# A change to a kernel

A Trainium2 kernel in raw Bass. Each change is traced through the code before it is run; then its result is given, and at the end why.

## The inputs

From the reference program:

~~~python
kernel_name = 'mk_flamingo_gated_d1_seqx_r8_f0e491'
~~~

The reference program's inputs, by name, type and shape:

~~~text
x: float32 [4, 256, 256]
ctx_512: float32 [4, 256, 64]
g_xattn: float32 [1]
g_ffn: float32 [1]
L0_xattn_q_norm_w: float32 [256]
L0_xattn_k_norm_w: float32 [64]
L0_xattn_w_out: float32 [256, 256]
L0_ffn_wq: float32 [256, 2048]
L0_ffn_bq: float32 [2048]
L0_ffn_wk: float32 [256, 2048]
L0_ffn_bk: float32 [2048]
L0_ffn_wv: float32 [256, 2048]
L0_ffn_bv: float32 [2048]
L0_ffn_wo: float32 [2048, 256]
L0_ffn_bo: float32 [256]
L0_ffn_ln1_w: float32 [256]
L0_ffn_ln1_b: float32 [256]
L0_ffn_ln2_w: float32 [256]
L0_ffn_ln2_b: float32 [256]
L0_ffn_w_gate: float32 [256, 4]
L0_ffn_we1: float32 [4, 256, 256]
L0_ffn_be1: float32 [4, 256]
L0_ffn_we2: float32 [4, 256, 256]
L0_ffn_be2: float32 [4, 256]
~~~

## The kernel

This version passes the check below. Parts that the changes do not touch are left out, as marked.

~~~python
from contextlib import ExitStack
import numpy as np
import concourse.bass as bass
from concourse import mybir
F32 = mybir.dt.float32
F32R = mybir.dt.float32r
BF16 = mybir.dt.bfloat16
I32 = mybir.dt.int32
U16 = mybir.dt.uint16
ALU = mybir.AluOpType
ACT = mybir.ActivationFunctionType
AX = mybir.AxisListType
P = 128
B, S, D = 4, 256, 256
NT = B * S // P
KT = D // P
# ... lines 17 to 21 left out
H, HD = 16, 128
NP = H // 2
U = 2 * B
NU = NP * U
LEAD = 6
E, I, IT = 4, 256, 2
NE = E * IT
WE_CUT = (KT * E * I + NE * D) // NP
# ... lines 30 to 32 left out
C_ID, C_MASK, C_XCOS, C_XSIN, C_RCOSQ, C_RSINQ, C_RCOSK, C_RSINK, C_TIE = 0, 128, 384, 416, 448, 704, 960, 1216, 1472
C_END = 1488
B_BQ, B_BK, B_L1W, B_L1B, B_L2W, B_L2B, B_BE1, B_END = 0, 16, 32, 34, 36, 38, 40, 48
R_QW, R_KW, R_BO, R_GX, R_GF, R_END = 0, 256, 320, 576, 577, 578
W_Q, W_K, W_V = 0, 1, 2
def build_kernel(nc, x, ctx_in, cst, cols, rows, bv, wqkv, wo, w_out_t, w_gate, be2, we, out):
    with ExitStack() as stack:
# ... lines 40 to 45 left out
        x_sb = sb("x_sb", [P, NT, D])
        ctx_sb = sb("ctx_sb", [P, NT, 64])
        cst_sb = sb("cst_sb", [P, C_END])
        bf_sb = sb("bf_sb", [P, 256], BF16)
        cols_sb = sb("cols_sb", [P, B_END])
        rows_sb = sb("rows_sb", [P, R_END])
        q_room = sb("q_room", [P, H * HD])
        bv_cols = sb("bv_cols", [P, H])
        bv_pair = sb("bv_pair", [P, 2, 2])
        w_out_sb = sb("w_out_sb", [P, KT, D])
        w_gate_sb = sb("w_gate_sb", [P, KT, 32])
        yacc = sb("yacc", [P, NT, D])
        hH = sb("hH", [P, KT, NT * P], F32R)
        hL = sb("hL", [P, KT, NT * P], F32R)
        mv = sb("mv", [P, NT, 2])
        bnst = sb("bnst", [P, NT, 6])
        small = sb("small", [P, 160])
        stg = sb("stg", [P, 3, KT, 256])
        stgo = sb("stgo", [P, 2, D])
        qk_parts = sb("qk_parts", [P, 2, 4 * KT * HD], F32R)
        wqkH = qk_parts[:, 0, :].rearrange("p (c k n) -> p c k n", c=4, k=KT)
        wqkL = qk_parts[:, 1, :].rearrange("p (c k n) -> p c k n", c=4, k=KT)
        wvH = sb("wvH", [P, KT, 256], F32R)
        wvL = sb("wvL", [P, KT, 256], F32R)
        woH = sb("woH", [P, 2, D], F32R)
# ... lines 71 to 78 stand in the diff
        sm = sb("sm", [P, 2, 384])
        nm = sb("nm", [P, 2, 2])
        rs = sb("rs", [P, 2, 2])
        probs = sb("probs", [P, 6, 512])
        PR = probs[:, 0:2, :]
        PTs = probs[:, 2:4, :]
        halves = sb("halves", [P, 2, 2, 384], U16)
# ... lines 86 to 92 left out
        we1H = weH[:, 0:2048].rearrange("p (k n) -> p k n", k=KT)
        we1L = weL[:, 0:2048].rearrange("p (k n) -> p k n", k=KT)
# ... lines 95 to 100 left out
        be2_rows = stg[:, 0:2, :, :].rearrange("p w k n -> p (w k n)").rearrange("p (e n) -> p e n", e=E)
        qn = sb("qn", [P, 2, D])
        kpack = V[:, :, :].rearrange("p t n -> p (t n)").bitcast(BF16).rearrange("p (n s d) -> p n s d", s=XS, d=XD)
        qpack = q_room[:, :].bitcast(BF16).rearrange("p (x t h s d) -> p x t h s d", x=2, t=2, h=8, s=XS)
        kT = yacc[:, :, :].rearrange("p t n -> p (t n)").bitcast(BF16).rearrange("p (b g n) -> p b g n", b=B, g=XG)
        qT = qk_room[:, :, :].rearrange("p a n -> p (a n)").bitcast(BF16).rearrange("p (x t h n) -> p x t h n", x=2, t=2, h=8)
        v_slots = room[:, 0:NT * XG * VP].rearrange("p (n d) -> p n d", d=VP)
# ... lines 108 to 112 left out
        onT = sb("onT", [P, KT, 2, P])
# ... lines 114 to 117 left out
        kf = yacc[:, 0:2, :].rearrange("p t n -> p (t n)").rearrange("p (t n) -> p t n", t=NT)
        kf2 = yacc[:, 2:4, :].rearrange("p t n -> p (t n)").rearrange("p (t n) -> p t n", t=NT)
        kr = yacc[:, 4:6, :].rearrange("p t n -> p (t n)").rearrange("p (t n) -> p t n", t=NT)
        nh = sb("nh", [P, 2, D])
        hT = sm[:, :, :].rearrange("p a n -> p (a n)")[:, 0:512].rearrange("p (k n) -> p k n", k=KT)
        bank = [ps(f"bank{n}") for n in range(8)]
        S_B = bank[0:2]
        PT_B = bank[2:4]
        O_B = bank[4:6]
# ... lines 127 to 136 stand in the diff
        s = {n: sem(n) for n in names.split()}
        def wait(eng, name, value):
            eng.wait_ge(s[name], value)
        x_v = x.rearrange("b (t p) d -> p (b t) d", p=P)
        ctx_v = ctx_in.rearrange("b (t p) d -> p (b t) d", p=P)
        out_v = out.rearrange("b (t p) d -> p (b t) d", p=P)
        def piece(k):
            g, j = divmod(k, 3)
# ... lines 145 to 148 left out
        for b in range(B):
            M6 += [("Q", b, 1, 0), ("Q", b, 1, 1)] + ([("OT", b - 1)] if b else [])
            M6 += [("Q", b + 1, 0, 0), ("Q", b + 1, 0, 1)] if b + 1 < B else []
            M7 += [("PJ", b), ("NT", b)]
        M6 += [("OT", B - 1)]
        m6 = {e: n for n, e in enumerate(M6)}
        m7 = {e: n for n, e in enumerate(M7)}
        NPX = XP * B
        def steps(eng, step, peeled=1):
            for j in range(U):
                step(0, j)
            with eng.Fori(1, NP - peeled) as i:
                for j in range(U):
                    step(i, j)
            for i in range(NP - peeled, NP):
                for j in range(U):
# ... lines 165 to 167 left out
        def unrolled_steps(step):
            for T in range(NU + 6):
                step(*divmod(T, U))
        def unit(i, j, lag):
            if not isinstance(i, int):
                return True
            return 0 <= U * i + j - lag < NU
        def chunk_at(j):
            return (j + LEAD) % 4, (j + LEAD) // 4 % 2
        def v_event(i, j):
            return j % 2 == 1 and (not isinstance(i, int) or (i < NP and 2 < B * i + (j + 3) // 2 < B * NP))
        def head_bias(j):
            return bv_pair[:, 0 if j >= 4 else 1, j % 2:j % 2 + 1]
        def value_bank(j):
            return bank[2 + j % 2]
        h2T = qk_room[:, :, :].rearrange("p a n -> p (a n)").rearrange("p (k n) -> p k n", k=KT)
        second_nh = (nh, on)
        def output_bank(m):
            return bank[5 if isinstance(m, int) and m == NU // 2 - 1 else 7]
        def first_bank(n):
            return bank[n]
        def out_bank(m, hf):
            return bank[(6, 2)[m % 2] + hf]
        bank_bf = [bank[n][:, :].bitcast(BF16) for n in (6, 7)]
        block = stack.enter_context(nc.Block())
        @block.sync
        def _(sp):
            for b in range(B):
                sp.dma_start(x_sb[:, 2 * b:2 * b + 2, :], x_v[:, 2 * b:2 * b + 2, :]).then_inc(s[f"d_x{b}"], 16)
                if b == 0:
                    sp.dma_start(cst_sb[:, 0:C_RCOSQ], cst[:, 0:C_RCOSQ]).then_inc(s["d_cst"], 16)
            sp.dma_start(cols_sb[:, :], cols).then_inc(s["d_cols"], 16)
            sp.dma_start(cst_sb[:, C_RCOSQ:C_END], cst[:, C_RCOSQ:C_END]).then_inc(s["d_rope"], 16)
            sp.dma_start(stg[:, :, :, :], wqkv[0]).then_inc(s["d_wqkv"], 16)
            sp.dma_start(stgo[:, :, :], wo[0]).then_inc(s["d_wo"], 16)
            sp.dma_start(w_out_sb[:, :, :], w_out_t).then_inc(s["d_wout"], 16)
            sp.dma_start(stge[:, :], we[0]).then_inc(s["d_we"], 16)
            sp.wait_ge(s["gate_zero"], 1)
            sp.dma_start(w_gate_sb[:, :, 0:E], w_gate).then_inc(s["d_small"], 16)
            sp.dma_start(bv_cols[:, :], bv.rearrange("o (h d) -> d (o h)", d=HD), allow_slow_non_contiguous=True).then_inc(s["d_bv"], 16)
            sp.wait_ge(s["wv_ready"], 1)
            sp.wait_ge(s["wqk_ready"], 4)
            sp.dma_start(stg[:, :, :, :], wqkv[1]).then_inc(s["d_wqkv"], 16)
            sp.wait_ge(s["wo_ready"], 1)
# ... lines 212 to 224 stand in the diff
                        sp.wait_ge(s["b_merge"], U * i + j - 4)
                    sp.dma_start_transpose(turned[:, (j - 1) % 4, :, :], halves[:, 1 - j % 2, :, :].rearrange("p h n -> p (h n)")).then_inc(s[f"d_pt{1 - j % 2}"], 16)
            unrolled_steps(step)
            sp.wait_ge(s["wqk_ready"], 4 * NP)
            sp.wait_ge(s["wv_ready"], NP)
            sp.dma_start(be2_rows, be2.rearrange("(o e) n -> o e n", o=1).to_broadcast([P, E, D])).then_inc(s["d_be"], 16)
            for b in range(B):
                sp.wait_ge(s["c_fin"], b + 1)
                sp.dma_start(out_v[:, 2 * b:2 * b + 2, :], yacc[:, 2 * b:2 * b + 2, :]).then_inc(s["d_out"], 16)
            sp.wait_ge(s["d_out"], 16 * B)
        @block.gpsimd
        def _(pool):
# ... lines 237 to 242 left out
            link(pool.memset(room[:, 0:NT * XG * VP], 0.0))
            pool.memset(v_slots[:, :, XD:XD + 1], 1.0).then_inc(s["va_ready"], 1)
            pool.wait_ge(s["d_rows"], 16)
            pool.wait_ge(s["d_cst"], 16)
# ... lines 247 to 265 left out
            def prep(b, X):
# ... lines 267 to 284 left out
                link(pool.tensor_tensor(r, f, part[:, :, 0, :], ALU.subtract))
                link(pool.tensor_copy(part[:, :, 3, :], r))
                link(pool.tensor_tensor(r, r, part[:, :, 3, :], ALU.subtract))
                pool.tensor_copy(part[:, :, 6, :], r).then_inc(s["q_parts"], 1)
                pool.wait_ge(s["q_parts"], 2 * b + X + 1)
            def low_qk(c, p):
                r, k = divmod(c, 2)
                col = B_BQ + 16 * k + 2 * p + r
                pool.tensor_copy(qk_bias[:, c:c + 1], cols_sb[:, bass.ds(col, 1)]).then_inc(s["wqk_bias"], 1)
                pool.wait_ge(s["wqk_half"], 4 * p + c + 1)
                pool.tensor_tensor(wqkL[:, c], stg[:, k, :, r * HD:(r + 1) * HD], wqkH[:, c].bitcast(F32),
                                   ALU.subtract).then_inc(s["wqk_ready"], 1)
            def low_v(p):
                pool.wait_ge(s["wv_half"], p + 1)
                pool.tensor_tensor(wvL[:, :, :], stg[:, W_V, :, :], wvH[:, :, :].bitcast(F32), ALU.subtract).then_inc(s["wv_ready"], 1)
            def low_o(p):
                pool.wait_ge(s["wo_half"], p + 1)
                pool.tensor_tensor(woL[:, :, :], stgo[:, :, :], woH[:, :, :].bitcast(F32), ALU.subtract).then_inc(s["wo_ready"], 1)
            prep(0, 0)
            prep(0, 1)
            pool.wait_ge(s["d_ctx"], 16)
# ... lines 306 to 315 left out
            pool.wait_ge(s["d_wqkv"], 16)
            pool.wait_ge(s["d_cols"], 16)
            for c in range(4):
                r, k = divmod(c, 2)
                pool.tensor_copy(wqkH[:, c], stg[:, k, :, r * HD:(r + 1) * HD]).then_inc(s["wqk_half"], 1)
                low_qk(c, 0)
            pool.tensor_copy(wvH[:, :, :], stg[:, W_V, :, :]).then_inc(s["wv_half"], 1)
            low_v(0)
            pool.wait_ge(s["d_wo"], 16)
            pool.tensor_copy(woH[:, :, :], stgo[:, :, :]).then_inc(s["wo_half"], 1)
            low_o(0)
            def hidden_low(b):
                if b < B - 1:
                    pool.wait_ge(s["hH_ready"], b + 1)
                else:
                    pool.wait_ge(s["hH_half"], 1)
# ... lines 332 to 345 stand in the diff
                pool.tensor_copy(bv_pair[:, slot, :], bv_cols[:, bass.ds(2 * i, 2)]).then_inc(s["bv_ready"], 1)
            def split(i, j):
                pool.wait_ge(s["b_norm"], U * i + j + 1)
                if unit(i, j, 2):
# ... lines 350 to 359 stand in the diff
                    if unit(i, j, 8):
                        pool.wait_ge(s["b_oL"], U * i - 4)
                    head_biases(i, 0)
                if j == 5 and not (isinstance(i, int) and i >= NP):
                    if unit(i, j, 8):
# ... lines 365 to 371 stand in the diff
                    low_o(i)
                if more and j == 4:
                    low_v(i + 1)
                if j == 7 and not (isinstance(i, int) and i >= NP):
                    pool.wait_ge(s["we_half"], i + 1)
                    cut = bass.ds(WE_CUT * i, WE_CUT)
                    pool.tensor_tensor(weL[:, cut], stge[:, :], weH[:, cut].bitcast(F32), ALU.subtract).then_inc(s["we_ready"], 1)
                if j == 5 and isinstance(i, int) and i == NP - 1:
# ... lines 380 to 386 stand in the diff
                cut = slice(256 * b, 256 * (b + 1))
                pool.tensor_tensor(hL[:, :, cut], h2T[:, :, cut], hH[:, :, cut].bitcast(F32), ALU.subtract).then_inc(s["c_h"], 1)
            def middle_low(n):
                pool.wait_ge(s["c_gH"], n + 1)
                pool.tensor_tensor(GL[:, (n // 2) % 2, n % 2, :], G[:, n % 2, :], GH[:, (n // 2) % 2, n % 2, :].bitcast(F32),
                                   ALU.subtract).then_inc(s["c_gL"], 1)
# ... lines 393 to 399 left out
        def _(act):
            act.dma_start(ctx_sb[:, :, :], ctx_v).then_inc(s["d_ctx"], 16)
            act.dma_start(rows_sb[:, :], rows.to_broadcast([P, R_END])).then_inc(s["d_rows"], 16)
            act.wait_ge(s["d_ctx"], 16)
            for t in range(NT):
                ins = act.activation(kf2[:, t, :], ctx_sb[:, t, :], ACT.Square, accum_out=small[:, 8 + t:9 + t])
                ins.then_inc(s["ssk_done"], 1)
            act.wait_ge(s["d_rows"], 16)
            act.activation(small[:, 96:98], rows_sb[:, R_GX:R_GX + 2], ACT.Tanh).then_inc(s["tanh_done"], 1)
            def q_evac(b, X, t):
                n = m6["Q", b, X, t]
                act.wait_ge(s["m6_pe"], n + 1)
                if b:
                    act.wait_ge(s["st_pe"], XP * (b - 1) + 6 * (X + 1))
                act.activation(qT[:, X, t, :, :].rearrange("p h n -> p (h n)"), bank_bf[0][:, :], ACT.Copy).then_inc(s["m6_free"], 1)
# ... lines 415 to 422 stand in the diff
                if m >= 2:
                    act.wait_ge(s["o_pe"], m - 1)
                act.activation(oT[:, m % 2, :], bank[4][:, 0:256], ACT.Copy).then_inc(s["oT_ready"], 1)
            def x_exp(p):
                m, z = divmod(p, 3)
                act.wait_ge(s["st_pe"], p + 1)
# ... lines 429 to 433 left out
            for p in range(NPX + VLAG):
                b, k = divmod(p, XP)
# ... lines 436 to 439 left out
                        o_evac(b - 1)
                    if k in (9, 10) and b + 1 < B:
                        q_evac(b + 1, 0, k - 9)
                if TLAG <= p < NPX + TLAG:
                    x_exp(p - TLAG)
                if k == 7 and b >= 2:
# ... lines 446 to 453 stand in the diff
                act.activation(hH[:, 0, cut], hT[:, 0, :], ACT.Copy).then_inc(s["hH_half"], 1)
                act.wait_ge(s["m7_free"], m7["NT", B - 1] + 1)
                act.activation(hH[:, 1, cut], hT[:, 1, :], ACT.Copy).then_inc(s["hH_ready"], 1)
# ... lines 457 to 466 stand in the diff
                more = not (isinstance(i, int) and i >= NP - 1)
                if unit(i, j, 3):
                    act.wait_ge(s[f"d_pt{1 - q}"], 16 * (4 * i + (j - 3) // 2 + 1))
                    if unit(i, j, 5):
                        act.wait_ge(s["b_pv"], T - 4)
                    act.activation(PTs[:, 1 - q, 0:384].bitcast(U16).rearrange("p (n h) -> p h n", h=2),
                                   turned[:, (j - 3) % 4, :, :].rearrange("p (h c) n -> p h (c n)", h=2), ACT.Copy).then_inc(s["b_merge"], 1)
                if unit(i, j, 0):
                    act.wait_ge(s["b_max"], T + 1)
                    if unit(i, j, 2):
                        act.wait_ge(s["b_split"], T - 1)
                    for t in range(2):
                        a, e = ((0, P), (P, 3 * P))[t]
                        ins = act.activation(PR[:, q, a:e], sm[:, q, a:e], ACT.Exp, bias=nm[:, q, t:t + 1], scale=-1.0,
                                             accum_out=rs[:, q, t:t + 1])
                        ins.then_inc(s["b_exp"], 1)
                if unit(i, j, 4):
                    if j % 8 in (0, 4):
                        act.wait_ge(s["bv_ready"], 2 * i + (1 if j == 4 else 0))
                    act.wait_ge(s["b_pv"], T - 3)
                    if unit(i, j, 8):
                        act.wait_ge(s["b_wo"], 4 * i + (j - 4) // 2 - 1)
                    act.activation(oH[:, ((j - 4) // 2) % 2, q, :], value_bank(j)[:, 0:256], ACT.Identity, bias=head_bias(j)).then_inc(s["b_oH"], 1)
                m = (j + 2) // 2
# ... lines 491 to 501 stand in the diff
                    act.activation(woH[:, :, :], stgo[:, :, :], ACT.Copy).then_inc(s["wo_half"], 1)
                if more and j == 4:
                    act.wait_ge(s["v_pe"], 4 * i + 4)
                    act.activation(wvH[:, :, :], stg[:, W_V, :, :], ACT.Copy).then_inc(s["wv_half"], 1)
                if j == 0 and not (isinstance(i, int) and (i == 0 or i >= NP)):
                    act.wait_ge(s["we_ready"], i)
                    act.dma_start(stge[:, :], we[bass.ds(i, 1)].rearrange("a p n -> (a p) n")).then_inc(s["d_we"], 16)
                if j == 7 and not (isinstance(i, int) and (i == 0 or i >= NP - 1)):
                    act.wait_ge(s["wo_ready"], i + 1)
                    act.dma_start(stgo[:, :, :], wo[bass.ds(i + 1, 1)].rearrange("a p w n -> (a p) w n")).then_inc(s["d_wo"], 16)
                if j == 6 and not (isinstance(i, int) and i >= NP):
                    act.wait_ge(s["d_we"], 16 * (i + 1))
                    act.activation(weH[:, bass.ds(WE_CUT * i, WE_CUT)], stge[:, :], ACT.Copy).then_inc(s["we_half"], 1)
                if j == 6 and not (isinstance(i, int) and i >= NP - 2):
                    act.wait_ge(s["wqk_ready"], 4 * (i + 2))
                    act.wait_ge(s["wv_ready"], i + 2)
                    act.dma_start(stg[:, :, :, :], wqkv[bass.ds(i + 2, 1)].rearrange("a p w k n -> (a p) w k n")).then_inc(s["d_wqkv"], 16)
            steps(act, step, 2)
            def hidden_high2(b):
                act.wait_ge(s["c_hT"], b + 1)
                act.activation(hH[:, :, 256 * b:256 * (b + 1)], h2T[:, :, 256 * b:256 * (b + 1)], ACT.Copy).then_inc(s["c_hH"], 1)
# ... lines 523 to 525 left out
            for n in range(2 * NE):
# ... lines 527 to 533 left out
                c, m = divmod(n, NE)
# ... lines 535 to 537 left out
                act.activation(G[:, n % 2, :], bank[n % 2][:, :], ACT.Gelu,
                               bias=cols_sb[:, B_BE1 + m:B_BE1 + m + 1]).then_inc(s["c_gelu"], 1)
# ... lines 540 to 542 left out
                act.activation(GH[:, (n // 2) % 2, n % 2, :], G[:, n % 2, :], ACT.Copy).then_inc(s["c_gH"], 1)
        @block.vector
        def _(dve):
# ... lines 546 to 562 left out
            dve.wait_ge(s["d_cst"], 16)
            dve.tensor_copy(ident_bf, ident)
            dve.tensor_scalar(mask_bf, cst_sb[:, C_MASK + P:C_MASK + 2 * P], -1.0, None, ALU.mult).then_inc(s["bf_ready"], 1)
            SM = lambda a, n: small[:, a:a + n]
            q_scale = lambda n: 32 + n if n < 2 else 54 + n
            def stats(first, last):
                for t in range(first, last):
                    if t % 2 == 0:
                        dve.wait_ge(s[f"d_x{t // 2}"], 16)
                    ins = dve.bn_stats(bnst[:, t, :], x_sb[:, t, :])
                link(ins)
                for t in range(first, last):
                    ins = dve.bn_aggr(mv[:, t, :], bnst[:, t, :])
                link(ins)
            stats(0, 2)
            dve.tensor_scalar(SM(16, 2), mv[:, 0:2, 1], 1.0 + EPS, EPS * EPS, ALU.mult, ALU.add)
            dve.wait_ge(s["ssk_done"], NT)
# ... lines 580 to 583 left out
            def norm_q(b):
                if b:
                    dve.wait_ge(s["q_parts"], 2 * b)
                for t in range(2):
                    n = 2 * b + t
                    ins = dve.tensor_scalar(qn[:, t, :], x_sb[:, n, :], mv[:, n, 0:1], small[:, q_scale(n):q_scale(n) + 1], ALU.subtract, ALU.mult)
                ins.then_inc(s["qn_ready"], 1)
            norm_q(0)
            link(dve.tensor_tensor(kr, ctx_sb[:, :, :], SM(34, 8).unsqueeze(2).to_broadcast([P, NT, 64]), ALU.mult))
# ... lines 593 to 605 left out
            link(dve.tensor_tensor(krv, kv, kpack[:, :, 0, :], ALU.subtract))
            link(dve.tensor_copy(kpack[:, :, 1, :], krv))
            link(dve.tensor_tensor(krv, krv, kpack[:, :, 1, :], ALU.subtract))
# ... lines 609 to 619 left out
            def k_out(b):
                dve.wait_ge(s["m7_pe"], m7["K", b] + 1)
                dve.tensor_copy(kT[:, b, :, :].rearrange("p g n -> p (g n)"), bank_bf[1][:, :]).then_inc(s["m7_free"], 1)
            k_out(0)
            pack(0, 0)
            stats(2, NT)
            k_out(1)
            link(dve.tensor_scalar(SM(48, 6), mv[:, 2:NT, 1], 1.0 + EPS, EPS * EPS, ALU.mult, ALU.add))
# ... lines 628 to 632 left out
            def norm_out(m):
                b, g = divmod(m, XG)
# ... lines 635 to 637 left out
                o = bank[5][:, 0:256].rearrange("p (t h d) -> p t h d", t=2, h=4)
# ... lines 639 to 644 left out
            def residual(b, phase):
                v, y, h, w = SM(112, 4), SM(116, 4), SM(120, 4), SM(136, 4)
                xb = x_sb[:, 2 * b:2 * b + 2, :]
                if phase == 0:
                    dve.wait_ge(s["m7_pe"], m7["PJ", b] + 1)
                    dve.wait_ge(s["tanh_done"], 1)
                    ins = dve.scalar_tensor_tensor(xb.rearrange("p t n -> p (t n)"), bank[7][:, :], small[:, 96:97],
                                                   xb.rearrange("p t n -> p (t n)"), ALU.mult, ALU.add)
                    ins.then_inc(s["m7_free"], 1)
                if phase == 1:
                    dve.wait_ge(s["m7_free"], m7["PJ", b] + 1)
                    for t in range(2):
                        ins = dve.bn_stats(bnst[:, t, :], x_sb[:, 2 * b + t, :])
                    link(ins)
                    for t in range(2):
                        ins = dve.bn_aggr(mv[:, 2 * b + t, :], bnst[:, t, :])
                    link(ins)
                if phase == 2:
                    dve.tensor_scalar(v[:, 0:2], mv[:, 2 * b:2 * b + 2, 1], EPS, None, ALU.add)
                    link(dve.tensor_scalar(v[:, 2:4], mv[:, 2 * b:2 * b + 2, 1], 1.0 + EPS, EPS * EPS, ALU.mult, ALU.add))
                    rsqrt_seed(v, y, h)
                if 3 <= phase <= 5:
                    rsqrt_step(h, y, w, 4)
                if phase == 5:
                    if b:
                        dve.wait_ge(s["m7_pe"], m7["NT", b - 1] + 1)
                    for t in range(2):
# ... lines 672 to 681 stand in the diff
                                            cols_sb[:, bias + k:bias + k + 1], ALU.mult, ALU.add)
                return ins
            def hidden_t(b):
                dve.wait_ge(s["m7_pe"], m7["NT", b] + 1)
                if b == 0:
                    dve.wait_ge(s["d_cols"], 16)
                else:
                    dve.wait_ge(s["h_ready"], b)
                ins = affine(b, hT, 7, B_L1W, B_L1B)
                ins.then_inc(s["m7_free"], 1)
                dve.wait_ge(s["m7_free"], m7["NT", b] + 1)
                dve.memset(small[:, 110:111], 0.0).then_inc(s["hT_ready"], 1)
            def x_max(p):
                b, k = divmod(p, XP)
                g, t, heads = piece(k)
                m, z = divmod(p, 3)
# ... lines 698 to 703 left out
            for p in range(NPX + VLAG):
                b, k = divmod(p, XP)
# ... lines 706 to 713 left out
                if k == 6 and b >= 2:
                    hidden_t(b - 2)
                if p >= 9 and p % 3 == 0:
                    norm_out((p - 9) // 3)
                if k == 6 and b + 1 < B:
                    pack(b + 1, 0)
                if k == 11 and b + 1 < B:
                    pack(b + 1, 1)
                b1, phase = divmod(p - XP - 10, XP)
# ... lines 723 to 729 stand in the diff
                                                ALU.add, ALU.mult)
# ... lines 731 to 744 stand in the diff
            rope(0)
            rope(1)
            for phase in range(6):
                residual(B - 1, phase)
            dve.wait_ge(s["m7_pe"], m7["NT", B - 1] + 1)
            dve.wait_ge(s["h_ready"], B - 1)
            for k in range(KT):
                dve.tensor_scalar(hT[:, k, :], bank[7][:, 256 * k:256 * (k + 1)], cols_sb[:, B_L1W + k:B_L1W + k + 1],
                                  cols_sb[:, B_L1B + k:B_L1B + k + 1], ALU.mult, ALU.add).then_inc(s["hT_half" if k == 0 else "m7_free"], 1)
            dve.wait_ge(s["hH_ready"], B)
            tail = slice(256 * (B - 1), 256 * B)
            dve.tensor_tensor(hL[:, 1, tail], hT[:, 1, :], hH[:, 1, tail].bitcast(F32), ALU.subtract).then_inc(s["hL_half"], 1)
            rope(2)
            rope(3)
            def second_norm(b, phase, batches=1):
                n = 2 * batches
                v, y, h, w = SM(112, n), SM(116, n), SM(120, n), SM(136, n)
                if phase == 0:
                    dve.wait_ge(s["b_yadd"], NU // 2 - B + b + batches)
                    for t in range(n):
                        ins = dve.bn_stats(bnst[:, t, :], yacc[:, 2 * b + t, :])
                    link(ins)
                    for t in range(n):
                        ins = dve.bn_aggr(mv[:, 2 * b + t, :], bnst[:, t, :])
                    link(ins)
                if phase == 1:
                    link(dve.tensor_scalar(v, mv[:, 2 * b:2 * b + n, 1], EPS, None, ALU.add))
# ... lines 772 to 774 left out
                if phase == 5:
                    for t in range(n):
                        if b + t // 2 >= 2 and t % 2 == 0:
                            dve.wait_ge(s["c_tr"], b + t // 2 - 1)
                        ins = dve.tensor_scalar(second_nh[(b + t // 2) % 2][:, t % 2, :], yacc[:, 2 * b + t, :], mv[:, 2 * b + t, 0:1],
                                                y[:, t:t + 1], ALU.subtract, ALU.mult)
# ... lines 781 to 785 left out
            def o_low(i, j):
                dve.wait_ge(s["b_oH"], U * i + j - 3)
                h = oH[:, ((j - 4) // 2) % 2, j % 2, :]
                dve.scalar_tensor_tensor(oL[:, ((j - 4) // 2) % 2, j % 2, :], value_bank(j)[:, 0:256], head_bias(j), h.bitcast(F32),
                                         ALU.add, ALU.subtract).then_inc(s["b_oL"], 1)
            def maxima(i, j):
                T, q = U * i + j, j % 2
                dve.wait_ge(s["b_s"], T + 1)
                if unit(i, j, 2):
                    dve.wait_ge(s["b_exp"], 2 * (T - 1))
                dve.memset(small[:, 111:112], 0.0)
# ... lines 797 to 800 left out
            dve.wait_ge(s["h_ready"], B)
            dve.wait_ge(s["hL_half"], 1)
            maxima(0, 0)
            for n in range(4, LEAD):
                rope(n)
            dve.wait_ge(s["yacc_init"], B)
            while_exp = {63: [(0, 0)], 64: [(0, 1), (0, 2)], 65: [(0, 3)]}
            extra = {65: [(0, 4), (0, 5)],
                     66: [(1, 0), (1, 1)], 67: [(0, -1), (1, 2), (1, 3), (1, 4), (1, 5)], 68: [(1, -1)]}
            def step(i, j):
                T = U * i + j
                q = j % 2
                if unit(i, j, 0) and not (isinstance(i, int) and T == 0):
                    maxima(i, j)
                c, g = chunk_at(j)
# ... lines 816 to 822 stand in the diff
                    o_low(i, j)
                if last:
                    for b, phase in extra.get(T, []):
                        second_t(b) if phase < 0 else second_norm(b, phase)
                if j % 2 == 1 and unit(i, j, 7):
                    m = (j - 7) // 2
                    dve.wait_ge(s["b_wo"], B * i + m + 1)
                    b = m % B
                    y = yacc[:, 2 * b:2 * b + 2, :].rearrange("p t n -> p (t n)")
                    dve.tensor_tensor(y, y, output_bank(B * i + m)[:, :], ALU.add).then_inc(s["b_yadd"], 1)
                if isinstance(i, int):
                    for b, phase in while_exp.get(T, []):
                        second_norm(b, phase)
                if unit(i, j, 0):
                    dve.wait_ge(s["b_exp"], 2 * (T + 1))
                    dve.reciprocal(rs[:, q, :], rs[:, q, :]).then_inc(s["b_recip"], 1)
                    dve.wait_ge(s["b_recip"], T + 1)
# ... lines 840 to 843 left out
                for b, phase in extra.get(T, []) if isinstance(i, int) and not last else []:
# ... lines 845 to 853 left out
            dve.tensor_copy(nh[:, 0, :], bank[5][:, 0:256]).then_inc(s["c_lgT"], 1)
            dve.wait_ge(s["c_lg_pe"], 1)
            link(dve.tensor_copy(Gt(0, 32).rearrange("p (b t e) -> p t b e", t=2, e=E),
                                 bank[4][:, 0:256].rearrange("p (t b w) -> p t b w", t=2, b=B)[:, :, :, 0:E]))
            link(dve.tensor_reduce(Gt(96, 8), V3(0), AX.X, ALU.max))
            dve.tensor_tensor(V3(32), V3(0), Gt(96, 8).unsqueeze(2).to_broadcast([P, NT, E]), ALU.subtract).then_inc(s["c_gmax"], 1)
# ... lines 860 to 862 left out
            link(dve.tensor_tensor(V3(64), V3(64), Gt(112, 8).unsqueeze(2).to_broadcast([P, NT, E]), ALU.mult))
            Q4 = lambda a: gate[:, a:a + 128].rearrange("p (t e f) -> p t e f", e=E, f=E)
            for e in range(E):
                pe_ = V3(64)[:, :, e:e + 1].to_broadcast([P, NT, E])
# ... lines 867 to 869 left out
            tie = cst_sb[:, C_TIE:C_TIE + 16].unsqueeze(1).to_broadcast([P, NT, 16])
            q16 = gate[:, 248:376].rearrange("p (t f) -> p t f", t=NT)
# ... lines 872 to 882 left out
            dve.tensor_tensor(Gt(392, 8), Gt(384, 8), Gt(376, 8), ALU.subtract).then_inc(s["c_gdiff"], 1)
# ... lines 884 to 887 left out
            dve.tensor_tensor(V3(120), V3(120), Gt(256, 8).unsqueeze(2).to_broadcast([P, NT, E]), ALU.mult)
            link(dve.tensor_tensor(V3(152), V3(152), Gt(264, 8).unsqueeze(2).to_broadcast([P, NT, E]), ALU.mult))
# ... lines 890 to 892 left out
            for m in range(2 * E):
                c, e = divmod(m, E)
                for hf in range(2):
# ... lines 896 to 898 left out
                    for t in range(2):
                        n = 2 * b + t
                        ins = dve.scalar_tensor_tensor(yacc[:, n, :], be2_rows[:, e, :], gate[:, 4 * n + e:4 * n + e + 1], yacc[:, n, :],
                                                       ALU.mult, ALU.add)
                    ins.then_inc(s["c_be"], 1)
                for hf in range(2):
# ... lines 905 to 907 left out
                    for t in range(2):
                        n = 2 * b + t
                        ins = dve.scalar_tensor_tensor(yacc[:, n, :], out_bank(m, hf)[:, 256 * t:256 * (t + 1)],
                                                       gate[:, 4 * n + e:4 * n + e + 1], yacc[:, n, :], ALU.mult, ALU.add)
                    ins.then_inc(s["c_acc"], 1)
                    if e == E - 1:
# ... lines 914 to 916 left out
                        dve.scalar_tensor_tensor(y, y, small[:, 97:98], xb, ALU.mult, ALU.add).then_inc(s["c_fin"], 1)
        @block.tensor
        def _(pe):
            pe.wait_ge(s["bf_ready"], 1)
            pe.wait_ge(s["d_cst"], 16)
            pe.wait_ge(s["kpack_ready"], 1)
            def k_turn(b):
                if b:
                    pe.wait_ge(s["m7_free"], b)
# ... lines 926 to 929 left out
                ins.then_inc(s["m7_pe"], 1)
# ... lines 931 to 946 left out
            def out_project(b):
                n = m7["PJ", b]
                pe.wait_ge(s["m6_free"], m6["OT", b] + 1)
                pe.wait_ge(s["m7_free"], n)
                if b == 0:
                    pe.wait_ge(s["d_wout"], 16)
# ... lines 953 to 955 left out
                ins.then_inc(s["m7_pe"], 1)
            def norm_turn(b):
                n = m7["NT", b]
                pe.wait_ge(s["nh_ready"], b + 1)
                pe.wait_ge(s["m7_free"], n)
# ... lines 961 to 963 left out
                ins.then_inc(s["m7_pe"], 1)
            def x_scores(p):
# ... lines 966 to 969 left out
                if k == 0:
                    pe.wait_ge(s["m7_free"], b + 1)
# ... lines 972 to 1001 left out
            def x_values(m):
# ... lines 1003 to 1008 left out
                for kt, t in ((0, 0), (0, 1), (1, 1)):
                    for n in range(4):
                        z, c = (0, n) if t == 0 else (1 + n // 2, 2 * kt + n % 2)
                        ins = pe.matmul(bank[4][32 * n:32 * (n + 1), t * P:(t + 1) * P], v_slots[:, XG * (2 * b + kt) + g, :],
                                        prob_slot(m, z)[:, c * P:(c + 1) * P], start=(kt == 0), stop=(kt == t))
                ins.then_inc(s["pv_pe"], 1)
            def o_turn(m):
# ... lines 1016 to 1018 left out
                for t in range(2):
                    ins = pe.transpose(bank[5][:, t * P:(t + 1) * P], oT[:, m % 2, t * P:(t + 1) * P], ident)
# ... lines 1021 to 1029 left out
            def project_first(n, halves=(0, 1)):
                for k in halves:
                    l, r = (wqkH[:, n, k, :], wqkL[:, n, k, :]), (hH[:, k, 0:512], hL[:, k, 0:512])
                    for m, (a, b) in enumerate(((0, 1), (1, 0), (0, 0))):
                        ins = pe.matmul(first_bank(n)[:, :], l[a], r[b], start=(k == 0 and m == 0), stop=(k == 1 and m == 2))
                if 1 in halves:
                    ins.then_inc(s["chunk_pe"], 1)
# ... lines 1037 to 1042 left out
            for p in range(NPX + VLAG):
                b, k = divmod(p, XP)
# ... lines 1045 to 1056 left out
                if p == NPX + TLAG - 1:
                    pe.wait_ge(s["h_ready"], 2)
# ... lines 1059 to 1067 left out
            def project_qk(n, q, c, g, guard):
# ... lines 1069 to 1071 left out
                three(O_B[q][:, :], [((wqkH[:, c, k, :], wqkL[:, c, k, :]), (hH[:, k, cut], hL[:, k, cut])) for k in range(KT)]).then_inc(s["chunk_pe"], 1)
            def project_v(m, b, guard):
                if guard:
                    pe.wait_ge(s["v_ready"], m)
                for t in range(2):
                    cut = slice((2 * b + t) * P, (2 * b + t + 1) * P)
                    ins = three(bank[6][:, 256 * t:256 * (t + 1)], [((hH[:, k, cut], hL[:, k, cut]), (wvH[:, k, :], wvL[:, k, :])) for k in range(KT)])
                ins.then_inc(s["v_pe"], 1)
            def scores(i, j):
                T = U * i + j
                b, r = j // 2, j % 2
                pe.wait_ge(s["rope_done"], U * i + 4 * (j // 4) + 2 * r + 2)
                if unit(i, j, 2):
                    pe.wait_ge(s["b_max"], T - 1)
                first, second, both = (slice(256 * b + x, 256 * b + y) for x, y in ((0, P), (P, 2 * P), (0, 2 * P)))
                pe.matmul(S_B[j % 2][:, 0:P], QT[:, 2 * r, first], QT[:, 2 * r + 1, first], start=True, stop=True)
                pe.matmul(S_B[j % 2][:, P:3 * P], QT[:, 2 * r, second], QT[:, 2 * r + 1, both], start=True, stop=True).then_inc(s["b_s"], 1)
# ... lines 1089 to 1091 left out
            project_first(1, (0,))
            out_turn(B - 1)
            project_first(1, (1,))
            out_project(B - 1)
            pe.wait_ge(s["s_exp"], NPX)
            project_first(2)
            pe.wait_ge(s["wv_ready"], 1)
# ... lines 1099 to 1107 stand in the diff
            pe.wait_ge(s["h_ready"], B)
            pe.wait_ge(s["hL_half"], 1)
            project_qk(4, 0, 0, 1, False)
            project_qk(5, 1, 1, 1, False)
            def step(i, j):
                T = U * i + j
                q = j % 2
                early = isinstance(i, int) and (T == 0 or T > NU - LEAD)
                if unit(i, j, 0) and not early:
                    scores(i, j)
                if isinstance(i, int) and NU - LEAD <= T < NU - 1:
                    scores(*divmod(T + 1, U))
                if unit(i, j, -LEAD):
# ... lines 1121 to 1123 left out
                    project_qk(T + LEAD, q, c, g, True)
                if unit(i, j, 4):
                    u = (j - 4) % U
                    b, r = u // 2, u % 2
                    pe.wait_ge(s["b_merge"], T - 3)
                    pe.wait_ge(s["v_ready"], 4 * i + (j - 4) // 2 + 1)
                    if unit(i, j, 6):
                        pe.wait_ge(s["b_oL"], T - 5)
                    pe.matmul(value_bank(j)[:, 0:256], V[:, 2 * b, r * HD:(r + 1) * HD], PTs[:, q, 0:256], start=True, stop=False)
                    pe.matmul(value_bank(j)[:, P:256], V[:, 2 * b + 1, r * HD:(r + 1) * HD], PTs[:, q, 256:384], start=False, stop=True).then_inc(s["b_pv"], 1)
# ... lines 1134 to 1137 left out
                if j % 2 == 0 and unit(i, j, 6):
# ... lines 1139 to 1141 left out
                    if not (isinstance(i, int) and (i == 0 and mo == 0 or B * i + mo == NU // 2 - 1)):
# ... lines 1143 to 1147 left out
            def second_turn(b):
# ... lines 1149 to 1151 left out
                for k in range(KT):
                    for t in range(2):
                        ins = pe.transpose(bank[4][:, (2 * k + t) * P:(2 * k + t + 1) * P], second_nh[b % 2][:, t, k * P:(k + 1) * P], ident)
                ins.then_inc(s["c_tr"], 1)
            def step_and_turns(i, j):
                step(i, j)
                if isinstance(i, int) and i == NP and j in (3, 5):
                    second_turn((j - 3) // 2)
            steps(pe, step_and_turns)
            def middle_part(n, first, size):
                c, m = divmod(n, NE)
                cut = slice(512 * c + first, 512 * c + first + size)
                return three(bank[n % 2][:, first:first + size],
                             [((we1H[:, k, m * P:(m + 1) * P], we1L[:, k, m * P:(m + 1) * P]), (hH[:, k, cut], hL[:, k, cut])) for k in range(KT)])
# ... lines 1166 to 1171 left out
            def expert_out(m):
                c, e = divmod(m, E)
# ... lines 1174 to 1184 left out
            pe.wait_ge(s["we_ready"], NP)
# ... lines 1186 to 1196 left out
            pe.wait_ge(s["d_small"], 16)
# ... lines 1198 to 1217 left out
def constants():
# ... lines 1219 to 1232 left out
    scale = f(-1.0 / np.sqrt(HD))
# ... lines 1234 to 1276 left out
~~~

## The check

Each version is built for the chip and then run in the instruction-level simulator with its race detector on. The run must end, and the outputs must be finite and agree with the reference within bounds. A version can fail by a data race, a semaphore race, a deadlock, NaN or inf, wrong values, a read of memory that it has not written, or a refusal by the build. The simulator fills memory that was never written with NaN and refuses most reads of bytes that still belong to an earlier tile.

## Change 1, to the kernel above

~~~diff
--- before.py
+++ after.py
@@ -71,8 +71,9 @@
         woL = sb("woL", [P, 2, D], F32R)
         qk_bias = sb("qk_bias", [P, 4])
         qk_room = sb("qk_room", [P, 4, 512])
-        qk_t = qk_room[:, 0:2, :]
-        qk_sw = qk_room[:, 2:4, :]
+        q_slots = q_room[:, :].rearrange("p (a n) -> p a n", a=4)
+        qk_t = [qk_room[:, 0, :], qk_room[:, 1, :], q_slots[:, 0, :], q_slots[:, 1, :]]
+        qk_sw = [qk_room[:, 2, :], qk_room[:, 3, :], q_slots[:, 2, :], q_slots[:, 3, :]]
         room = sb("room", [P, 4 * NT * P])
         QT = room[:, 0:4 * NT * P].rearrange("p (c n) -> p c n", c=4)
         V = sb("V", [P, NT, 256])
@@ -127,10 +128,10 @@
         ident = cst_sb[:, C_ID:C_ID + P]
         ident_bf = bf_sb[:, 0:P]
         mask_bf = bf_sb[:, P:2 * P]
-        names = """d_x0 d_x1 d_x2 d_x3 d_ctx d_cst d_rope d_cols d_rows d_bv d_wout d_small d_wqkv d_wo d_we d_sw0 d_sw1 d_out
+        names = """d_x0 d_x1 d_x2 d_x3 d_ctx d_cst d_rope d_cols d_rows d_bv d_wout d_small d_wqkv d_wo d_we d_sw0 d_sw1 d_sw2 d_sw3 d_out
         bf_ready dve_seq pool_seq ssk_done wtab_ready va_ready qn_ready q_parts qpack_ready kpack_ready
         m6_pe m7_pe m6_free m7_free s_pe s_max st_pe s_exp pv_pe oT_ready o_pe o_done tanh_done
-        nh_ready res_ready hT_half hH_half hL_half yacc_init hT_ready hH_ready h_ready we_half we_ready
+        nh_ready res_ready hT_half hT_done hH_half hL_half yacc_init hT_ready hH_ready h_ready we_half we_ready
         wqk_ready wqk_half wqk_bias wv_ready wv_half wo_ready wo_half b_recip c_gmax c_gexp c_gdiff chunk_pe chunk_sin chunk_cos rope_done bv_ready
         b_s b_max b_exp b_norm b_split d_pt0 d_pt1 b_merge b_pv b_oH b_oL b_wo b_yadd v_pe v_ready
         c_nh c_tr c_hT c_hH c_h gate_zero d_be c_logit c_lgT c_lg_pe c_be c_mid c_gelu c_gH c_gL c_exp_pe c_acc c_fin"""
@@ -212,13 +213,13 @@
             sp.dma_start(stgo[:, :, :], wo[1]).then_inc(s["d_wo"], 16)
             def swap(n, q):
                 sp.wait_ge(s["chunk_sin"], n + 1)
-                sp.dma_start(qk_sw[0:64, q, :], qk_t[64:128, q, :]).then_inc(s[f"d_sw{q}"], 16)
-                sp.dma_start(qk_sw[64:128, q, :], qk_t[0:64, q, :]).then_inc(s[f"d_sw{q}"], 16)
+                sp.dma_start(qk_sw[q][0:64, :], qk_t[q][64:128, :]).then_inc(s[f"d_sw{q}"], 16)
+                sp.dma_start(qk_sw[q][64:128, :], qk_t[q][0:64, :]).then_inc(s[f"d_sw{q}"], 16)
             for n in range(LEAD):
-                swap(n, n % 2)
+                swap(n, n % 4)
             def step(i, j):
                 if unit(i, j, -LEAD):
-                    swap(U * i + j + LEAD, j % 2)
+                    swap(U * i + j + LEAD, (j + LEAD) % 4)
                 if unit(i, j, 1):
                     sp.wait_ge(s["b_split"], U * i + j)
                     if unit(i, j, 5):
@@ -332,14 +333,20 @@
                 cut = slice(256 * b, 256 * (b + 1))
                 parts = slice(0, KT if b < B - 1 else 1)
                 pool.tensor_tensor(hL[:, parts, cut], hT[:, parts, :], hH[:, parts, cut].bitcast(F32), ALU.subtract).then_inc(s["h_ready"], 1)
-                pool.wait_ge(s["res_ready"], b + 1)
                 y = yacc[:, 2 * b:2 * b + 2, :]
+                if b < B - 1:
+                    pool.wait_ge(s["res_ready"], b + 1)
+                else:
+                    for t in range(2):
+                        n = 2 * b + t
+                        pool.tensor_scalar(yacc[:, n, :], x_sb[:, n, :], mv[:, n, 0:1], small[:, 116 + t:117 + t], ALU.subtract, ALU.mult).then_inc(s["res_ready"], 1)
+                    pool.wait_ge(s["res_ready"], B + 1)
                 pool.tensor_tensor(y, y, rows_sb[:, R_BO:R_BO + D].unsqueeze(1).to_broadcast([P, 2, D]), ALU.add).then_inc(s["yacc_init"], 1)
             def rope_add(n, sw_count, q, c, g):
                 pool.wait_ge(s["chunk_cos"], n + 1)
                 pool.wait_ge(s[f"d_sw{q}"], sw_count)
                 v = QT[:, c, 512 * g:512 * (g + 1)]
-                pool.tensor_tensor(v, v, qk_sw[:, q, :], ALU.subtract).then_inc(s["rope_done"], 1)
+                pool.tensor_tensor(v, v, qk_sw[q], ALU.subtract).then_inc(s["rope_done"], 1)
             for b in range(B - 1):
                 hidden_low(b)
             def head_biases(i, slot):
@@ -350,10 +357,13 @@
                     pool.wait_ge(s[f"d_pt{j % 2}"], 16 * (4 * i + j // 2))
                 pool.tensor_copy(halves[:, j % 2, :, :], PR[:, j % 2, 0:384].bitcast(U16).rearrange("p (n h) -> p h n", h=2)).then_inc(s["b_split"], 1)
             pool.wait_ge(s["d_bv"], 16)
+            pool.wait_ge(s["nh_ready"], B)
             for n in range(LEAD):
-                rope_add(n, 32 * (n // 2 + 1), n % 2, n % 4, n // 4)
+                rope_add(n, 32 * (n // 4 + 1), n % 4, n % 4, n // 4)
                 if n == 1:
                     hidden_low(B - 1)
+                if n >= 4:
+                    low_qk(n - 4, 1)
             def step(i, j):
                 more = not (isinstance(i, int) and i >= NP - 1)
                 if j == 4 and not (isinstance(i, int) and i >= NP):
@@ -365,7 +375,10 @@
                         pool.wait_ge(s["b_oL"], U * i)
                     head_biases(i, 1)
                 if more and j < 4:
-                    low_qk(j, i + 1)
+                    if i:
+                        low_qk(j, i + 1)
+                    elif j < 2:
+                        low_qk(j + 2, 1)
                 if unit(i, j, 0):
                     split(i, j)
                 if j == 5 and not (isinstance(i, int) and (i == 0 or i >= NP - 1)):
@@ -380,7 +393,7 @@
                     low_o(i)
                 if unit(i, j, -LEAD):
                     c, g = chunk_at(j)
-                    rope_add(U * i + j + LEAD, 32 * (4 * i + (j + LEAD) // 2 + 1), j % 2, c, g)
+                    rope_add(U * i + j + LEAD, 32 * (2 * i + (j + LEAD) // 4 + 1), (j + LEAD) % 4, c, g)
             unrolled_steps(step)
             def hidden_low2(b):
                 pool.wait_ge(s["c_hH"], b + 1)
@@ -415,8 +428,18 @@
             def o_evac(b):
                 act.wait_ge(s["m6_pe"], m6["OT", b] + 1)
                 act.activation(onT[:, :, :, :].rearrange("p k t n -> p (k t n)"), bank[6][:, :], ACT.Copy).then_inc(s["m6_free"], 1)
+            def hidden_t(b):
+                act.wait_ge(s["m7_pe"], m7["NT", b] + 1)
+                act.wait_ge(s["h_ready"], b)
+                for k in range(KT):
+                    ins = act.activation(hT[:, k, :], bank[7][:, 256 * k:256 * (k + 1)], ACT.Identity, bias=cols_sb[:, B_L1B + k:B_L1B + k + 1],
+                                         scale=cols_sb[:, B_L1W + k:B_L1W + k + 1])
+                    ins.then_inc(s["hT_done"], 1)
+                act.wait_ge(s["hT_done"], KT)
+                act.memzero(small[:, 110:111]).then_inc(s["m7_free"], 1)
             def h_high(b):
-                act.wait_ge(s["hT_ready"], b + 1)
+                if b < B - 2:
+                    act.wait_ge(s["hT_ready"], b + 1)
                 act.activation(hH[:, :, 256 * b:256 * (b + 1)], hT[:, :, :], ACT.Copy).then_inc(s["hH_ready"], 1)
             def oT_evac(m):
                 act.wait_ge(s["pv_pe"], m + 1)
@@ -446,8 +469,9 @@
                     h_high(b - 2)
                 if p >= 7 and p % 3 == 1:
                     oT_evac((p - 7) // 3)
+            hidden_t(B - 2)
+            h_high(B - 2)
             o_evac(B - 1)
-            h_high(B - 2)
             def last_h_high():
                 cut = slice(256 * (B - 1), 256 * B)
                 act.wait_ge(s["hT_half"], 1)
@@ -457,10 +481,18 @@
             def v_out(m, b):
                 act.wait_ge(s["v_pe"], m + 1)
                 act.activation(V[:, 2 * b:2 * b + 2, :].rearrange("p t n -> p (t n)"), bank[6][:, :], ACT.Copy).then_inc(s["v_ready"], 1)
+            def high_qk(i, c):
+                if c == 0:
+                    act.wait_ge(s["d_wqkv"], 16 * (i + 2))
+                act.wait_ge(s["chunk_pe"], U * i + c + 5)
+                r, k = divmod(c, 2)
+                act.activation(wqkH[:, c], stg[:, k, :, r * HD:(r + 1) * HD], ACT.Copy).then_inc(s["wqk_half"], 1)
             v_out(0, 0)
             v_out(1, 1)
             last_h_high()
             v_out(2, 2)
+            high_qk(0, 0)
+            high_qk(0, 1)
             def step(i, j):
                 T = U * i + j
                 q = j % 2
@@ -491,11 +523,10 @@
                 if j % 2 == 0 and (not isinstance(i, int) or (2 < B * i + m < B * NP)):
                     v_out(B * i + m, m % B)
                 if more and j < 4:
-                    if j == 0:
-                        act.wait_ge(s["d_wqkv"], 16 * (i + 2))
-                    act.wait_ge(s["chunk_pe"], U * i + j + 5)
-                    r, k = divmod(j, 2)
-                    act.activation(wqkH[:, j], stg[:, k, :, r * HD:(r + 1) * HD], ACT.Copy).then_inc(s["wqk_half"], 1)
+                    if i if isinstance(i, int) else True:
+                        high_qk(i, j)
+                    elif j < 2:
+                        high_qk(0, j + 2)
                 if j == 5 and not (isinstance(i, int) and (i == 0 or i >= NP)):
                     act.wait_ge(s["d_wo"], 16 * (i + 1))
                     act.wait_ge(s["b_wo"], 4 * i)
@@ -672,10 +703,11 @@
                         n = 2 * b + t
                         ins = dve.tensor_scalar(nh[:, t, :], x_sb[:, n, :], mv[:, n, 0:1], y[:, 2 + t:3 + t], ALU.subtract, ALU.mult)
                     ins.then_inc(s["nh_ready"], 1)
-                    for t in range(2):
-                        n = 2 * b + t
-                        ins = dve.tensor_scalar(yacc[:, n, :], x_sb[:, n, :], mv[:, n, 0:1], y[:, t:t + 1], ALU.subtract, ALU.mult)
-                    ins.then_inc(s["res_ready"], 1)
+                    if b < B - 1:
+                        for t in range(2):
+                            n = 2 * b + t
+                            ins = dve.tensor_scalar(yacc[:, n, :], x_sb[:, n, :], mv[:, n, 0:1], y[:, t:t + 1], ALU.subtract, ALU.mult)
+                        ins.then_inc(s["res_ready"], 1)
             def affine(b, dst, bank_n, w, bias):
                 for k in range(KT):
                     ins = dve.tensor_scalar(dst[:, k, :], bank[bank_n][:, 256 * k:256 * (k + 1)], cols_sb[:, w + k:w + k + 1],
@@ -723,7 +755,6 @@
                 if b1 >= 0 and phase < 6:
                     residual(b1, phase)
             norm_out(NPX // 3 - 1)
-            hidden_t(B - 2)
             def rope_part(out, source, c, col):
                 return dve.scalar_tensor_tensor(out.rearrange("p (b t) -> p b t", b=2), source[:, :].rearrange("p (b t) -> p b t", b=2),
                                                 qk_bias[:, c:c + 1], cst_sb[:, col:col + 256].unsqueeze(1).to_broadcast([P, 2, 256]),
@@ -731,14 +762,14 @@
             def rope_sin(n, q, c, source, guard):
                 dve.wait_ge(s["chunk_pe"], n + 1)
                 if guard:
-                    dve.wait_ge(s["rope_done"], n - 1)
-                rope_part(qk_t[:, q, :], source, c, C_RSINK if c % 2 else C_RSINQ).then_inc(s["chunk_sin"], 1)
+                    dve.wait_ge(s["rope_done"], n - 3)
+                rope_part(qk_t[q], source, c, C_RSINK if c % 2 else C_RSINQ).then_inc(s["chunk_sin"], 1)
             def rope_cos(source, c, cols_):
                 rope_part(QT[:, c, cols_], source, c, C_RCOSK if c % 2 else C_RCOSQ).then_inc(s["chunk_cos"], 1)
             groups = (slice(0, 512), slice(512, 1024))
             def rope(n):
                 source = first_bank(n) if n < 4 else O_B[n % 2]
-                rope_sin(n, n % 2, n % 4, source, n >= 2)
+                rope_sin(n, n % 4, n % 4, source, n >= 4)
                 rope_cos(source, n % 4, groups[n // 4])
             dve.wait_ge(s["d_rope"], 16)
             dve.wait_ge(s["wqk_bias"], 4)
@@ -816,7 +847,7 @@
                 if unit(i, j, -LEAD):
                     if 2 <= j < 6:
                         dve.wait_ge(s["wqk_bias"], 4 * (i + 1) + j - 2 + 1)
-                    rope_sin(T + LEAD, q, c, O_B[q], True)
+                    rope_sin(T + LEAD, (j + LEAD) % 4, c, O_B[q], True)
                     rope_cos(O_B[q], c, groups[g])
                 last = isinstance(i, int) and i == NP
                 if unit(i, j, 4) and last:
@@ -1099,9 +1130,9 @@
             pe.wait_ge(s["m6_free"], len(M6))
             project_v(0, 0, False)
             project_v(1, 1, True)
-            scores(0, 0)
             norm_turn(B - 1)
             project_first(3)
+            scores(0, 0)
             pe.wait_ge(s["h_ready"], 3)
             project_v(2, 2, True)
             pe.wait_ge(s["m7_free"], len(M7))
~~~

### Trace

1. Hunks in order.
 - qk_t and qk_sw become four slots each: qk_room rows 0 to 3, plus q_room in four 512-wide rows.
 - Semaphores d_sw2, d_sw3 and hT_done are added.
 - SP swaps use slot n % 4.
 - Pool's hidden_low(3) now writes yacc[6:8] itself (two res_ready increments, wait B + 1). rope_add indexes a list.
 - Pool waits nh_ready B before the first rope_adds. low_qk(0,1) and low_qk(1,1) move ahead of the steps. In pair 0 the steps run low_qk(j + 2, 1) at j = 0, 1.
 - Act gains hidden_t(B - 2), with activations into hT and a memzero of small[110]; o_evac(3) moves after h_high(2).
 - Act gains high_qk; c = 0, 1 of pair 1 run before the steps, c = 2, 3 at j = 0, 1.
 - DVE drops hidden_t(2) and the last yacc residual. The rope guard becomes n - 3.
 - PE's scores(0,0) moves after project_first(3).

2. Slot arithmetic. q_room is 2048 floats wide (H*HD = 16*128), so a=4 gives 512-float rows, matching a chunk. Chunk n = 8i + j + 6. n // 4 = 2i + (j + 6) // 4, so `32 * (2 * i + (j + LEAD) // 4 + 1)` is the count for slot n % 4. For n = 6 it is 64 on slot 2 (uses 2 and 6); for n = 63 (i = 7, j = 1) it is 32*(14 + 1 + 1) = 512, which is 16 uses. The counts agree.

3. Is a slot overwritten too soon? rope_sin(4) waits rope_done >= 1. That is rope_add(0), which waited d_sw0 >= 32, so both DMAs have read qk_t[0] and Pool has read qk_sw[0]. The next DMA into qk_sw[0] waits chunk_sin 5, issued after that guard. The two DMAs of a chunk share a semaphore but only the full 32 is awaited, as the Trainium skill's DMA page requires. The ring is ordered by `dve.wait_ge(s["rope_done"], n - 3)`.

4. Who held q_room before? qpack, read by PE turns of the cross-attention queries. rope(2) writes q_slots[0] after chunk_pe 3. PE matmuls complete in program order by the Trainium skill's TensorE page, so the Q turns, which precede project_first(2), are done. Any alias in left-out lines is not visible.

5. hidden_t(2) on Act. It waits m7_pe for NT 2 and h_ready 2, so Pool has read hT for batch 1. d_cols reaches Act through DVE's hidden_t(0), hT_ready and h_high(0). `act.wait_ge(s["hT_done"], KT)` precedes the m7_free increment and h_high(2). small[110] was last written by DVE before hT_ready 2, which h_high(1) waited on. Out_project(3) waits m7_free, so the changed incrementer keeps its turn. Does o_evac(3) behind hidden_t(2) close a cycle? NT 2 precedes PJ 3 in M7, and norm_turn(2) needs DVE's residual(2), not OT 3, so no cycle appears.

6. Pool's residual for batch 3. `pool.wait_ge(s["nh_ready"], B)` orders the reads of x_sb, mv and small[116:118] after DVE's chain. DVE gives res_ready 3 increments, Pool 2, total 5 = B + 1. DVE rewrites small[116] only in second_norm, after `dve.wait_ge(s["yacc_init"], B)`. kT's last rows, aliased by yacc[6:8], were read by PE before PJ 3, which precedes nh_ready 4. Does the wait deadlock? DVE runs rope(0), rope(1) unguarded and then residual(3), and PE reaches norm_turn(3) without rope_done, since scores(0,0) now stands after it. It resolves.

7. scores(0,0) needs rope_done 2 and bank 0 free. rope_add(0) waits chunk_cos 1, so DVE has finished bank 0. project_first(3) uses bank 3 only. Ordered.

8. Now the early low_qk. Its first line has no wait: `pool.tensor_copy(qk_bias[:, c:c + 1], cols_sb[:, bass.ds(col, 1)])`. DVE reads the same column in rope_part, `qk_bias[:, c:c + 1]`, for every chunk n with n % 4 = c. Pair 0 comprises chunks 0 to 7, so column 0 is last used by chunk 4, column 1 by 5, column 2 by 6, column 3 by 7.
 - low_qk(0,1) follows rope_add(4), which waited chunk_cos 5: chunk 4 finished. Safe.
 - low_qk(1,1) follows rope_add(5), chunk_cos 6. Safe.

9. Is column 2 safe as well? At Pool step (0,0), more is true and i = 0, so `elif j < 2: low_qk(j + 2, 1)` runs low_qk(2,1) at the top of the step. Chunk 6 is the chunk of that step: chunk_at(0) = (6 % 4, 6 // 4 % 2) = (2, 1). Its rope_add(6), whose chunk_cos 7 wait would prove DVE is done, stands at the end of the same step. Formerly low_qk(2, 1) ran at step 2, two steps after rope_add(6).

10. Can another wait order it? Pool's last waits before the copy are chunk_cos 6, d_sw1 and `wqk_half` 4 + 1 + 1 = 6. That last comes from Act's high_qk(0,1), which waits chunk_pe 6; none of these implies that DVE has read column 2 for chunk 6. The wait wqk_half 7 comes after the copy, and its producer, high_qk(0,2), waits only chunk_pe 0 + 2 + 5 = 7, PE's projection rather than DVE's reads. On the other side, DVE at T = 0 runs `rope_sin(T + LEAD, ...)` after chunk_pe 7 and rope_done 3; `if 2 <= j < 6` skips the wqk_bias wait at j = 0. Neither direction is ordered.

11. The same at step (0,1): low_qk(3,1) writes column 3 before rope_add(7), while chunk 7 (c = 3) is roped by DVE at T = 1. Pool has by then chunk_cos 7 from rope_add(6), not 8. Also unordered.

12. Consequence if the copy wins: chunk 6 would be roped with head pair 1's bias, wrong values. With a race detector the unordered pair is reported regardless of which lands first.

13. Remaining. wqkH[2] and wqkL[2] rewrites are held by chunk_pe 7, after PE's last pair-0 use. For i >= 1 the old position j stays, with rope_add(8i + 6) before low_qk(2). The Trainium skill does not say whether ScalarE has a memzero form; it does list adding, multiplying and copying there, so nothing printed marks it illegal.

14. The forecast rests on steps 9 to 11: qk_bias columns 2 and 3 rewritten by Pool while DVE's reads for chunks 6 and 7 of pair 0 have no order against them. The missing order is there on every schedule; wrong values need an unlucky one. A data race is expected first.

Verdict before the run: it fails with a data race (chance of passing: 6 in 100).

### Result

The version failed with a data race.

~~~text
RaceCondition: Single-core race (core 0)
WRITE(qk_bias) without proper synchronization with prior op READ(qk_bias) which is DVE instruction #301, but this WRITE is only synchronized with DVE instructions through #299.
Prior Instruction I-2699 : DVE TensorScalarPtr out=[dt.float32@room_set+2560:[[4096, 128], [1, 512]]] in=[dt.float32@bank4_set:[[512, 128], [1, 512]], dt.float32@qk_bias_set+2:[[4, 128], [1, 1]], dt.float32@cst_sb_set+448:[[1488, 128], [0, 2], [1, 256]]] op0=AluOpType.add reverse0=False op1=AluOpType.mult reverse1=False apply_transpose=False is_tensor_scalar_addr=False is_scalar_tensor_tensor=True is_tensor_tensor_scan=False negate_second_output=False  update:S[chunk_cos]++1
Current Instruction I-719 :  PL TensorCopy out=[dt.float32@qk_bias_set+2:[[4, 128], [1, 1]]] in=[dt.float32@cols_sb_set+3:[[48, 128], [1, 1]]]  update:S[wqk_bias]++1
~~~

## Trying a fix

Steps 9 to 11 found it: Pool's I-719 writes `qk_bias` column 2 from `cols_sb` column 3, `low_qk(2, 1)`, against DVE's chunk-6 read in I-2699. Column 3 has the same slip. Each copy belongs behind its own chunk's `rope_add`, whose `chunk_cos` wait supplies the order.

~~~diff
--- before.py
+++ after.py
@@ -378,6 +378,4 @@
                     if i:
                         low_qk(j, i + 1)
-                    elif j < 2:
-                        low_qk(j + 2, 1)
                 if unit(i, j, 0):
                     split(i, j)
@@ -395,4 +393,6 @@
                     c, g = chunk_at(j)
                     rope_add(U * i + j + LEAD, 32 * (2 * i + (j + LEAD) // 4 + 1), (j + LEAD) % 4, c, g)
+                    if i == 0 and j < 2:
+                        low_qk(j + 2, 1)
             unrolled_steps(step)
             def hidden_low2(b):
~~~

`rope_add(6)` and `rope_add(7)` wait for `chunk_cos` 7 and 8, so DVE has read columns 2 and 3 before Pool rewrites them. The order and counts of `wqk_bias`, `wqk_half` and `wqk_ready` stay the same. Act's `high_qk(0, 2)` and `high_qk(0, 3)` need `chunk_pe` 7 and 8, not the moved copies, so no cycle shows. The main risk is a later fault hidden by this stop, such as an alias of `q_room` in left-out lines. Chance of passing: 85 in 100.

The patched version passed the check.

The run confirms that ordering both copies behind their chunks' `rope_add` removes the race; columns 2 and 3 were not tested separately, and the patched version was not run on a chip. The patch cures the fault. It keeps both copies earlier than before the change, at the end of steps 0 and 1 instead of ahead of `split` in steps 2 and 3, but gives up their place ahead of `split` in steps 0 and 1. A `chunk_cos` wait of 7 + j directly before each copy, left where change 1 put it, was another possible order, not run.

## Why change 1 failed

The deciding rule, from the message and the code: a Pool overwrite needs a wait covering DVE's last read of the old value. Before the change, Pool's own program order put each of these copies after the `rope_add` that held such a wait. A chip could rope chunk 6 with pair 1's bias (not run).

The trace in hindsight. The forecast was right. Steps 9 and 10 decided it, with the pair that the message names.

Step 11, column 3 against chunk 7, holds by the same count (7 seen, 8 needed), though the run stopped at column 2. The patched version settles the simulator side of the open doubts it keeps unchanged: the four-slot ring, the yacc residual on Pool, `hidden_t` on Act and the legality of `act.memzero`. Step 4 rested partly on left-out lines about q_room.

To carry over. When a write over a single-buffered operand is moved earlier, find the last read of the old value by another engine, and check that a wait that covers this read, directly or through other waits, still stands before the write in the writer's program order, not later in the same step.
